# Adaptive-norm causal attention, expert-routed MLP, and gated feed-forward over sixteen batches

A Trainium2 kernel in raw Bass, and a series of changes to it. Each change is traced through the code, then its result is given.

The kernel runs three phases over 16 batches of 256 tokens, with each engine following its own program and counting semaphores ordering them. In phase one a software pipeline works on several batches at once: normalisation conditioned on a language index, projections, score maxima, a causal softmax, value products and an output projection into `side[1]`. The vector engine adds bias and residual into the single buffer `x1`, and the sync queue stores it to `x1_scratch` batch by batch. Phase two reads `x1_scratch` in 8 tiles of 512 tokens, applies a GELU layer and a second layer with per-batch expert columns, and writes `y_scratch`. Phase three runs the gated feed-forward layers with the weights in `ffn_w`, adds the residual and stores the output; `phase1_over` and `phase2_over` divide the phases.

## The inputs

The reference program's inputs, by name, type and shape:

~~~text
x: float32 [16, 256, 256]
itok_B_0_8: int32 [16]
itok_B_0_15: int32 [16]
L0_cond_W1: float32 [10, 256, 64]
L0_cond_b1: float32 [10, 64]
L0_cond_W2: float32 [10, 64, 256]
L0_cond_b2: float32 [10, 256]
L0_cond_gamma: float32 [10, 256]
L0_cond_beta: float32 [10, 256]
L0_attn_segment_pos: int32 [2, 512]
L0_attn_Wq: float32 [256, 256]
L0_attn_Wk: float32 [16, 256]
L0_attn_Wv: float32 [16, 256]
L0_attn_Wf: float32 [256, 256]
L0_attn_bf: float32 [256]
L0_cond2_fc1_w: float32 [1024, 256]
L0_cond2_fc1_b: float32 [1024]
L0_cond2_fc2_w: float32 [192, 1024]
L0_cond2_fc2_b: float32 [192]
L0_cond2_experts_w: float32 [16, 64, 1024]
L0_cond2_experts_b: float32 [16, 64]
L0_ffn_w1_w: float32 [1024, 256]
L0_ffn_w1_s: float32 [1024]
L0_ffn_w2_w: float32 [1024, 256]
L0_ffn_w2_s: float32 [1024]
L0_ffn_h1_w: float32 [1024, 1024]
L0_ffn_h1_s: float32 [1024]
L0_ffn_h2_w: float32 [1024, 1024]
L0_ffn_h2_s: float32 [1024]
L0_ffn_w3_w: float32 [256, 1024]
L0_ffn_w3_s: float32 [256]
~~~

## The kernel

This version passes the check below. Parts that the changes do not touch are left out, as marked.

~~~python
from contextlib import ExitStack
import numpy as np
import concourse.bass as bass
from concourse import mybir
F32 = mybir.dt.float32
F32R = mybir.dt.float32r
BF16 = mybir.dt.bfloat16
I32 = mybir.dt.int32
U32 = mybir.dt.uint32
ALU = mybir.AluOpType
ACT = mybir.ActivationFunctionType
AX = mybir.AxisListType
P = 128
B, T, D = 16, 256, 256
KD = D // P
NT = T // P
TOK = B * T
L, A = 10, 64
NH, HD = 16, 16
NP = NH // 2
SLOT = 64
HID = 1024
KH = HID // P
E, PART = 16, 64
SHARED = D - PART
EPS = 1e-5
QSCALE = HD ** -0.5
HEAD = 1
HEAD_STARTED = "xa_split expert_split y_ready yc_split out_ready unit_mm prod_ready act_ready y_stored c_act out_stored".split()
TW = 512
TILES = TOK // TW
BT = TW // T
W1_AT = 0
W2_AT = W1_AT + KD * HID
H1_AT = W2_AT + KD * HID
H2_AT = H1_AT + KH * HID
W3_AT = H2_AT + KH * HID
FFN_COLS = W3_AT + KH * D
LATE = (2, 5)
C_UNITS = 4 * KH + KD
FILLS = 6
UNITS = 2 * FILLS
CHECK = FFN_COLS // TILES
def max_fill(f):
    return (0, 4 * f, 4) if f < 2 else (1, 2 * (f - 2), 2)
def score_fill(f):
    if f in LATE:
        return 4 * LATE.index(f), 4, P, P
    return 2 * [0, 1, None, 2, 3][f], 2, 0, 0
def build(nc, x_t, x_tok, lang, expert, cond_w1, cond_w2, cond_vec, w_qv, w_k, w_f, b_f, ident_d, mask_d, sel_d,
          fc1_w, fc1_b, fc2_w, fc2_b, exp_w, exp_b, ffn_d, ffn_s, out_t):
    ctx = ExitStack()
    with ctx:
        def sb(name, shape, dt=F32, where=ctx):
            return where.enter_context(nc.sbuf_tensor(name, shape, dt))
        def sem(name):
            return ctx.enter_context(nc.semaphore(name))
        banks = [ctx.enter_context(nc.psum_tensor(f"bank{i}", [P, 512], F32)) for i in range(8)]
        ring, side, max_bank, score_bank = banks[0:2], banks[2:4], banks[4:6], banks[6:8]
        ffn_scratch = nc.dram_tensor("ffn_scratch", (P, FFN_COLS), F32).ap()
        x1_scratch = nc.dram_tensor("x1_scratch", (P, KD, TOK), F32).ap()
        y_scratch = nc.dram_tensor("y_scratch", (P, KD, TOK), F32).ap()
# ... lines 63 to 72 left out
        for name in """
# ... lines 74 to 78 left out
                score_mm exp_done masked early_mm early_out late_mm late_out
                pv_t_mm recip_done att_out att_t_mm att_t_out proj_mm x1_out resid_loaded x1_stored
                phase1_over phase2_over fc1_hi_made fc1_split fc2_loaded fc2_hi_made fc2_split
                xa_loaded xa_hi xa_split expert_loaded expert_hi expert_split bias_loaded
                unit_mm unit_act unit_dve raw_ready hi_ready act_ready y_hi y_ready y_stored
                bits_step bits_max bits_summed flag_ready
                yc_loaded yc_hi yc_split resid2_loaded sil_ready prod_ready c_mm c_act c_dve c_raw c_hi c_ready
                out_ready out_stored""".split():
            s[name] = sem(name)
        early = ExitStack()
# ... lines 89 to 162 left out
        block = ctx.enter_context(nc.Block())
        def is_first(n):
            return isinstance(n, int) and n == 0
        def is_second(n):
            return isinstance(n, int) and n == 1
# ... lines 168 to 176 left out
        def settle(eng, name):
            eng.sem_inc(s[name], 1)
        @block.sync
        def _(sp):
            def load_front(n):
                l = sp.value_load(lang[0:1, bass.ds(n, 1)], min_val=0, max_val=L - 1)
                if not is_first(n):
                    sp.wait_ge(s["adapted_mm"], n)
                sp.dma_start(xt[:, :, :], x_t[:, :, bass.ds(n * T, T)]).then_inc(s["front_loaded"], 16)
                sp.dma_start(w1c[:, :, :], cond_w1[bass.ds(l, 1)].rearrange("a p k h -> p (a k) h")).then_inc(s["front_loaded"], 16)
                sp.dma_start(w2c[:, :], cond_w2[bass.ds(l, 1)].rearrange("a p h -> p (a h)")).then_inc(s["front_loaded"], 16)
                if not is_first(n):
                    sp.wait_ge(s["u_out"], n)
                    sp.wait_ge(s["norm_t_out"], n)
# ... lines 191 to 193 left out
            def load_resid(b):
                if not is_first(b):
                    sp.wait_ge(s["x1_out"], KD * b)
                sp.dma_start(resid[:, :, :], x_t[:, :, bass.ds(b * T, T)]).then_inc(s["resid_loaded"], 16)
            def store_x1(b):
                sp.wait_ge(s["x1_out"], KD * (b + 1))
                sp.dma_start(x1_scratch[:, :, bass.ds(b * T, T)], x1[:, :, :]).then_inc(s["x1_stored"], 16)
            load_front(0)
            sp.dma_start(ident[:, :], ident_d).then_inc(s["const_loaded"], 16)
            sp.dma_start(wqv[:, :, :], w_qv).then_inc(s["const_loaded"], 16)
            sp.dma_start(wk[:, :, :], w_k).then_inc(s["const_loaded"], 16)
            sp.dma_start(wf[:, :, :], w_f).then_inc(s["const_loaded"], 16)
            sp.dma_start(bf[:, :], b_f).then_inc(s["const_loaded"], 16)
            sp.dma_start(mask[:, :, :], mask_d).then_inc(s["const_loaded"], 16)
            sp.dma_start(sel_raw[:, :], sel_d).then_inc(s["sel_loaded"], 16)
            load_resid(0)
            sp.dma_start(fc1_raw[:, :], fc1_w).then_inc(s["raw_loaded"], 16)
            sp.dma_start(fc1_bias[:, :], fc1_b).then_inc(s["raw_loaded"], 16)
            sp.dma_start(scales[:, :], ffn_s).then_inc(s["raw_loaded"], 16)
            load_front(1)
            sp.dma_start(ffn_scratch, ffn_d).then_inc(s["ffn_copied"], 16)
            sp.wait_ge(s["ffn_copied"], 16)
            sp.dma_start(ffn_w[:, :].bitcast(F32), ffn_scratch).then_inc(s["ffn_loaded"], 16)
            load_front(2)
            with sp.Fori(0, B - 3) as b:
                load_front(b + 3)
                store_x1(b)
                load_resid(b + 1)
            store_x1(B - 3)
            load_resid(B - 2)
            store_x1(B - 2)
            load_resid(B - 1)
            store_x1(B - 1)
            sp.wait_ge(s["x1_stored"], 16 * B)
            sp.wait_ge(s["phase1_over"], 4)
            sp.dma_start(xa[:, :, :], x1_scratch[:, :, 0:TW]).then_inc(s["xa_loaded"], 16)
            sp.dma_start(fc2_raw[:, :, :], fc2_w).then_inc(s["fc2_loaded"], 16)
            def load_expert(t):
                for j in range(BT):
                    e = sp.value_load(expert[0:1, bass.ds(t * BT + j, 1)], min_val=0, max_val=E - 1)
                    sp.dma_start(exp_raw[:, j], exp_w[bass.ds(e, 1)].rearrange("a p k h -> p (a k) h")).then_inc(s["expert_loaded"], 16)
                    sp.dma_start(fc2_bias[SHARED - P:P, 1 + j:2 + j], exp_b[bass.ds(e, 1)].rearrange("a p o -> p (a o)")).then_inc(s["bias_loaded"], 16)
            sp.dma_start(fc2_bias[:, 0:1], fc2_b[0]).then_inc(s["bias_loaded"], 16)
            for j in range(BT):
                sp.dma_start(fc2_bias[0:SHARED - P, 1 + j:2 + j], fc2_b[1, 0:SHARED - P]).then_inc(s["bias_loaded"], 16)
            def load_x(t):
                sp.wait_ge(s["xa_split"], HEAD + t)
                sp.dma_start(xa[:, :, :], x1_scratch[:, :, bass.ds(t * TW, TW)]).then_inc(s["xa_loaded"], 16)
            def cond2_tile(t, more):
                if not is_first(t):
                    sp.wait_ge(s["expert_split"], HEAD + BT * t)
                    sp.wait_ge(s["y_ready"], HEAD + (1 + BT) * t)
                    settle(sp, "sp_settled")
                load_expert(t)
                if more:
                    load_x(t + 1)
                sp.wait_ge(s["y_ready"], HEAD + (1 + BT) * (t + 1))
                sp.dma_start(y_scratch[:, :, bass.ds(t * TW, TW)], y[:, :, :]).then_inc(s["y_stored"], 16)
            with sp.Fori(0, TILES - 1) as t:
                cond2_tile(t, True)
            cond2_tile(TILES - 1, False)
            sp.wait_ge(s["y_stored"], HEAD + 16 * TILES)
            sp.wait_ge(s["phase2_over"], 4)
            def load_y(t):
                if not is_first(t):
                    sp.wait_ge(s["yc_split"], HEAD + t)
                sp.dma_start(yc[:, :, :], y_scratch[:, :, bass.ds(t * TW, TW)]).then_inc(s["yc_loaded"], 16)
            def ffn_tile(t, more):
                if not is_first(t):
                    sp.wait_ge(s["out_ready"], HEAD + KD * t)
                sp.dma_start(resid2[:, :, :], x1_scratch[:, :, bass.ds(t * TW, TW)]).then_inc(s["resid2_loaded"], 16)
                if more:
                    load_y(t + 1)
                sp.wait_ge(s["out_ready"], HEAD + KD * (t + 1))
                sp.dma_start(out_t[:, :, bass.ds(t * TW, TW)], outs[:, :, :]).then_inc(s["out_stored"], 16)
            load_y(0)
            with sp.Fori(0, TILES - 1) as t:
                ffn_tile(t, True)
            ffn_tile(TILES - 1, False)
            sp.wait_ge(s["out_stored"], HEAD + 16 * TILES)
        @block.gpsimd
        def _(pool):
            for name in HEAD_STARTED:
                pool.sem_inc(s[name], HEAD)
            nc.gpsimd.memset(q_parts[:, :, :, :], 0.0).then_inc(s["const_made"], 1)
# ... lines 279 to 288 left out
            def rstd_of(n):
                pool.wait_ge(s["veps_ready"], n + 1)
                if isinstance(n, int) and n == 0:
                    pool.wait_ge(s["const_made"], 6)
                nc.gpsimd.tensor_tensor(rstd[:, :], veps[:, :], half[:, :], ALU.pow).then_inc(s["rstd_ready"], 1)
            def high_again(n, t):
                pool.wait_ge(s["q_hi"], NT * n + t + 1)
                settle(pool, "pool_settled")
                nc.gpsimd.tensor_copy(q_parts[:, t, :, 2 * HD:3 * HD], q_parts[:, t, :, 0:HD]).then_inc(s["q_again"], 1)
            def move_keys(n, odd, late):
                pool.wait_ge(s["keys_low"], n + 1)
                pool.wait_ge(s["keys_out"], n + 1)
                if late:
                    pool.wait_ge(s["score_mm"], UNITS * (n - 1))
                settle(pool, "pool_settled")
                nc.gpsimd.tensor_copy(keys[odd][:, :], keys_new[:, :].bitcast(F32)).then_inc(s["keys_moved"], 1)
            def move_values(n, odd, late):
                pool.wait_ge(s["qv_out"], NT * (n + 1))
                if late:
                    pool.wait_ge(s["late_mm"], n - 1)
                settle(pool, "pool_settled")
                nc.gpsimd.tensor_copy(values[odd][:, :, :], values_new[:, :, :]).then_inc(s["values_moved"], 1)
            def causal(b, f):
                pool.wait_ge(s["exp_done"], UNITS * b + 2 * f + 2)
                settle(pool, "pool_settled")
                first = score_fill(f)[0]
                v = p1[:, first // 4] if f in LATE else p0[:, first // 2]
                v = v.rearrange("p a c t -> p (a c) t")[:, :, 0:P]
                nc.gpsimd.affine_select(out=v, in_=v, compare_op=ALU.is_ge, fill=0.0, base=0,
                                        pattern=[[0, v.shape[1]], [1, P]], channel_multiplier=-1).then_inc(s["masked"], 1)
            def iteration(b, odd, front, maxima, softmax, tail):
                if maxima:
                    move_keys(b + 1, 1 - odd, tail)
                if softmax:
                    causal(b, 0)
                if maxima:
                    move_values(b + 1, 1 - odd, tail)
                if front:
                    rstd_of(b + 2)
                if softmax:
                    for f in range(1, 4):
                        causal(b, f)
                if front:
                    high_again(b + 2, 0)
                if softmax:
                    causal(b, 4)
                    causal(b, 5)
                if front:
                    high_again(b + 2, 1)
# ... lines 338 to 344 left out
            with pool.Fori(0, TILES) as t:
                pool.wait_ge(s["expert_loaded"], 16 * BT * (t + 1))
                pool.wait_ge(s["unit_mm"], HEAD + (KH + KD) * t)
                settle(pool, "pool_settled")
                for j in range(BT):
                    nc.gpsimd.tensor_copy(fc2b_hi[:, :, j, SHARED - P:P], exp_raw[:, j]).then_inc(s["expert_hi"], 1)
                pool.wait_ge(s["expert_hi"], BT * (t + 1))
                for j in range(BT):
                    nc.gpsimd.tensor_tensor(fc2b_lo[:, :, j, SHARED - P:P], exp_raw[:, j], fc2b_hi[:, :, j, SHARED - P:P].bitcast(F32), ALU.subtract).then_inc(s["expert_split"], 1)
            pool.wait_ge(s["expert_split"], HEAD + BT * TILES)
            pool.sem_inc(s["phase2_over"], 1)
        @block.scalar
        def _(act):
            def hidden(n):
                act.wait_ge(s["hidden_mm"], n + 1)
                nc.scalar.activation(h_t[0:A, :], side[0][0:A, 0:T], ACT.Relu, bias=vec[0:A, 4:5]).then_inc(s["hidden_out"], 1)
            def affine(n):
                act.wait_ge(s["norm_t_mm"], n + 1)
                for k in range(KD):
                    last = nc.scalar.activation(norm_t[:, k, :], side[0][:, k * T:(k + 1) * T], ACT.Identity,
                                                bias=vec[:, 2 + k:3 + k], scale=vec[:, k:k + 1])
                last.then_inc(s["norm_t_out"], 1)
            def queries_out(n, odd, t, j):
                act.wait_ge(s["q_t_mm"], 4 * n + 2 * t + j + 1)
                nc.scalar.activation(q_t[odd][:, 4 * j:4 * (j + 1), t * P:(t + 1) * P], ring[j][:, :].rearrange("p (c t) -> p c t", c=4),
                                     ACT.Copy).then_inc(s["q_t_out"], 1)
            def exponential(b, u):
                act.wait_ge(s["score_mm"], UNITS * b + u + 1)
                f, par = u // 2, u % 2
                first = score_fill(f)[0]
                dst = p1[:, first // 4, par] if f in LATE else p0[:, first // 2, par]
                nc.scalar.activation(dst.rearrange("p c t -> p (c t)"), score_bank[par][:, :], ACT.Exp).then_inc(s["exp_done"], 1)
            def products_out(b, late):
                act.wait_ge(s["late_mm" if late else "early_mm"], b + 1)
                g = 2 if late else 0
                nc.scalar.activation(pv[:, g:g + 2, :], ring[0 if late else 1][:, :].rearrange("p (g t) -> p g t", g=2),
                                     ACT.Copy).then_inc(s["late_out" if late else "early_out"], 1)
            def attention_out(b):
                act.wait_ge(s["att_t_mm"], b + 1)
                nc.scalar.activation(att_t[:, :, :], side[1][:, :].rearrange("p (k t) -> p k t", k=KD), ACT.Copy).then_inc(s["att_t_out"], 1)
            def maxima_out(n, odd):
                act.wait_ge(s["max_t_mm"], n + 1)
                nc.scalar.activation(m_t[odd][:, :], side[0][:, 0:T], ACT.Copy).then_inc(s["max_t_out"], 1)
            def iteration(b, odd, front, maxima, softmax, tail):
                if maxima:
                    queries_out(b + 1, 1 - odd, 0, 0)
                    queries_out(b + 1, 1 - odd, 0, 1)
                if softmax:
                    exponential(b, 0)
                if front:
                    hidden(b + 2)
                if softmax:
                    exponential(b, 1)
                if tail:
                    products_out(b - 1, True)
                if softmax:
                    exponential(b, 2)
                    exponential(b, 3)
                if maxima:
                    queries_out(b + 1, 1 - odd, 1, 0)
                    queries_out(b + 1, 1 - odd, 1, 1)
                if softmax:
                    for u in range(4, 7):
                        exponential(b, u)
                if front:
                    affine(b + 2)
                if softmax:
                    exponential(b, 7)
                    products_out(b, False)
                if tail:
                    attention_out(b - 1)
                if softmax:
                    for u in range(8, UNITS):
                        exponential(b, u)
                if maxima:
                    maxima_out(b + 1, 1 - odd)
# ... lines 421 to 429 left out
            with act.Fori(0, TILES) as t:
                for m in range(KH):
                    act.wait_ge(s["unit_mm"], HEAD + (KH + KD) * t + m + 1)
                    if m >= 2:
                        act.wait_ge(s["act_ready"], HEAD + KH * t + m - 1)
                    else:
                        act.wait_ge(s["act_ready"], HEAD + KH * t)
                    nc.scalar.activation(g_raw[:, m % 2, :], banks[m % 6][:, :], ACT.Gelu, bias=fc1_bias[:, m:m + 1]).then_inc(s["raw_ready"], 1)
            act.wait_ge(s["raw_ready"], KH * TILES)
            act.sem_inc(s["phase2_over"], 1)
            act.wait_ge(s["phase2_over"], 4)
            with act.Fori(0, TILES) as t:
                for m in range(KH):
                    act.wait_ge(s["c_mm"], C_UNITS * t + 2 * m + 1)
                    if m >= 2:
                        act.wait_ge(s["prod_ready"], HEAD + KH * t + m - 1)
                    else:
                        act.wait_ge(s["prod_ready"], HEAD + KH * t)
                    nc.scalar.activation(sil[:, m % 2, :], banks[(2 * m) % 8][:, :], ACT.Silu, scale=SC_W1[:, m:m + 1]).then_inc(s["sil_ready"], 1)
                for layer in range(2):
                    for m in range(KH):
# ... lines 451 to 453 left out
                        sc = (SC_H1, SC_H2)[layer]
                        nc.scalar.activation(h_raw[:, m % 2, :], banks[g % 8][:, :], ACT.Gelu, scale=sc[:, m:m + 1]).then_inc(s["c_act"], 1)
        @block.vector
        def _(dve):
# ... lines 458 to 469 left out
            def normalise(n):
                dve.wait_ge(s["rstd_ready"], n + 1)
                for t in range(NT):
                    nc.vector.tensor_scalar(norm[:, t, :], u[:, t, :], moments[:, t, 0:1], rstd[:, t:t + 1],
                                            ALU.subtract, ALU.mult).then_inc(s["norm_ready"], 1)
            def keys_of(n):
                dve.wait_ge(s["keys_mm"], n + 1)
                if not is_first(n):
                    dve.wait_ge(s["keys_moved"], n)
                src = side[0]
# ... lines 480 to 483 left out
            def queries_of(n, t):
                dve.wait_ge(s["qv_mm"], NT * n + t + 1)
                if not is_first(n):
                    dve.wait_ge(s["values_moved"], n)
                src = side[t]
# ... lines 489 to 493 left out
                nc.vector.tensor_copy(values_new[:, t, 0:HD], src[:, D:D + HD]).then_inc(s["qv_out"], 1)
            def maximum(n, u):
                dve.wait_ge(s["max_mm"], UNITS * n + u + 1)
                t, first, pairs = max_fill(u // 2)
                nc.vector.tensor_reduce(neg_max[:, t, first:first + pairs, u % 2],
                                        max_bank[u % 2][:, :].rearrange("p (c k) -> p c k", c=pairs),
                                        AX.X, ALU.max, negate=True).then_inc(s["max_out"], 1)
            def split_maxima(b):
                dve.wait_ge(s["max_out"], UNITS * (b + 1))
                nm = neg_max[:, :, :, :].rearrange("p t c a -> p t (c a)")
                for half_ in range(2):
                    nc.vector.tensor_copy(m2[:, :, half_, 0:NH].bitcast(F32R), nm).then_inc(s["m2_hi"], 1)
                dve.wait_ge(s["m2_hi"], 2 * (b + 1))
                for half_ in range(2):
                    nc.vector.tensor_tensor(m2[:, :, half_, NH:2 * NH].bitcast(F32R), nm, m2[:, :, half_, 0:NH], ALU.subtract).then_inc(s["m2_ready"], 1)
            def attention(b, t):
                dve.wait_ge(s["pv_t_mm"], NT * b + t + 1)
                o = side[t][:, :].rearrange("p (h c) -> p h c", h=NH)
                nc.vector.reciprocal(recip[:, t, :], o[:, :, HD]).then_inc(s["recip_done"], 1)
                dve.wait_ge(s["recip_done"], NT * b + t + 1)
                nc.vector.tensor_tensor(att[:, t, :].rearrange("p (h c) -> p h c", h=NH), o[:, :, 0:HD],
                                        recip[:, t, :].rearrange("p (h c) -> p h c", c=1).broadcast_to([P, NH, HD]), ALU.mult).then_inc(s["att_out"], 1)
            def add_residual(b):
                dve.wait_ge(s["resid_loaded"], 16 * (b + 1))
                if not is_first(b):
                    dve.wait_ge(s["x1_stored"], 16 * b)
                dve.wait_ge(s["proj_mm"], b + 1)
                for m in range(KD):
                    nc.vector.scalar_tensor_tensor(out=x1[:, m, :], in0=side[1][:, m * T:(m + 1) * T], scalar=bf[:, m:m + 1], in1=resid[:, m, :],
                                                   op0=ALU.add, op1=ALU.add).then_inc(s["x1_out"], 1)
            def iteration(b, odd, front, maxima, softmax, tail):
                if maxima:
                    for u in range(4):
                        maximum(b + 1, u)
                if front:
                    add_adapted(b + 2)
                if maxima:
                    maximum(b + 1, 4)
                    maximum(b + 1, 5)
                if tail:
                    attention(b - 1, 0)
                if maxima:
                    maximum(b + 1, 6)
                if tail:
                    attention(b - 1, 1)
                if front:
                    normalise(b + 2)
                if maxima:
                    for u in range(7, 10):
                        maximum(b + 1, u)
                if front:
                    keys_of(b + 2)
                if maxima:
                    maximum(b + 1, 10)
                    maximum(b + 1, 11)
                    split_maxima(b + 1)
                if front:
                    queries_of(b + 2, 0)
                if tail:
                    add_residual(b - 1)
                if front:
                    queries_of(b + 2, 1)
            nc.vector.memset(h_t[A:A + 1, :], 1.0).then_inc(s["row_made"], 1)
            dve.wait_ge(s["front_loaded"], 80)
            dve.wait_ge(s["const_made"], 6)
            dve.wait_ge(s["const_loaded"], 96)
            add_adapted(0)
            normalise(0)
            keys_of(0)
            queries_of(0, 0)
            queries_of(0, 1)
            all_iterations(dve, iteration)
            dve.wait_ge(s["raw_loaded"], 48)
            nc.vector.tensor_copy(fc1_hi[:, :, :], fc1_raw[:, :].rearrange("p (k h) -> p k h", k=KD)).then_inc(s["fc1_hi_made"], 1)
            dve.wait_ge(s["fc1_hi_made"], 1)
            nc.vector.tensor_tensor(fc1_lo[:, :, :], fc1_raw[:, :].rearrange("p (k h) -> p k h", k=KD), fc1_hi[:, :, :].bitcast(F32),
                                    ALU.subtract).then_inc(s["fc1_split"], 1)
            attention(B - 1, 0)
            attention(B - 1, 1)
            add_residual(B - 1)
            dve.wait_ge(s["x1_out"], KD * B)
            dve.wait_ge(s["fc1_split"], 1)
            dve.sem_inc(s["phase1_over"], 1)
            dve.wait_ge(s["phase1_over"], 4)
            dve.wait_ge(s["x1_stored"], 16 * B)
            nc.vector.memset(bits[:, :], 0.0).then_inc(s["bits_step"], 1)
            dve.wait_ge(s["ffn_loaded"], 16)
            def split_x(t):
                dve.wait_ge(s["xa_loaded"], 16 * (t + 1))
                if not is_first(t):
                    dve.wait_ge(s["unit_mm"], HEAD + (KH + KD) * (t - 1) + KH)
                nc.vector.tensor_copy(xa_hi[:, :, :], xa[:, :, :]).then_inc(s["xa_hi"], 1)
                dve.wait_ge(s["xa_hi"], t + 1)
                nc.vector.tensor_tensor(xa_lo[:, :, :], xa[:, :, :], xa_hi[:, :, :].bitcast(F32), ALU.subtract).then_inc(s["xa_split"], 1)
            def cond2_tile(t, more):
                for m in range(KH):
                    dve.wait_ge(s["raw_ready"], KH * t + m + 1)
                    nc.vector.tensor_copy(g_hi[:, m, :], g_raw[:, m % 2, :]).then_inc(s["hi_ready"], 1)
                    dve.wait_ge(s["hi_ready"], KH * t + m + 1)
                    nc.vector.tensor_tensor(g_lo[:, m, :], g_raw[:, m % 2, :], g_hi[:, m, :].bitcast(F32), ALU.subtract).then_inc(s["act_ready"], 1)
                if more:
                    split_x(t + 1)
                dve.wait_ge(s["bits_step"], t + 1)
                nc.vector.tensor_tensor(bits[:, :], bits[:, :], ffn_w[:, bass.ds(t * CHECK, CHECK)].bitcast(U32), ALU.bitwise_or).then_inc(s["bits_step"], 1)
                dve.wait_ge(s["bias_loaded"], 16 * (1 + BT) + 16 * BT * (t + 1))
                if not is_first(t):
                    dve.wait_ge(s["y_stored"], HEAD + 16 * t)
                dve.wait_ge(s["unit_mm"], HEAD + (KH + KD) * t + KH + 1)
                nc.vector.tensor_scalar(y[:, 0, :], banks[6][:, :], fc2_bias[:, 0:1], None, ALU.add).then_inc(s["y_ready"], 1)
                dve.wait_ge(s["unit_mm"], HEAD + (KH + KD) * t + KH + 2)
                for j in range(BT):
                    nc.vector.tensor_scalar(y[:, 1, j * T:(j + 1) * T], banks[7][:, j * T:(j + 1) * T], fc2_bias[:, 1 + j:2 + j], None, ALU.add).then_inc(s["y_ready"], 1)
            def split_fc2():
                dve.wait_ge(s["fc2_loaded"], 16)
# ... lines 608 to 627 left out
            nc.vector.tensor_copy(low_count[:, :], banks[2][0:1, 0:1]).then_inc(s["flag_ready"], 1)
            dve.wait_ge(s["y_ready"], HEAD + 3 * TILES)
            dve.wait_ge(s["flag_ready"], 1)
            dve.sem_inc(s["phase2_over"], 1)
            dve.wait_ge(s["phase2_over"], 4)
            def split(dst_hi, dst_lo, src, done):
                nc.vector.tensor_copy(dst_hi, src).then_inc(s["c_hi"], 1)
                dve.wait_ge(s["c_hi"], done + 1)
                nc.vector.tensor_tensor(dst_lo, src, dst_hi.bitcast(F32), ALU.subtract).then_inc(s["c_ready"], 1)
            def split_y(t):
                dve.wait_ge(s["yc_loaded"], 16 * (t + 1))
                if not is_first(t):
                    dve.wait_ge(s["c_mm"], C_UNITS * (t - 1) + 2 * KH)
                nc.vector.tensor_copy(yc_hi[:, :, :], yc[:, :, :]).then_inc(s["yc_hi"], 1)
                dve.wait_ge(s["yc_hi"], t + 1)
                nc.vector.tensor_tensor(yc_lo[:, :, :], yc[:, :, :], yc_hi[:, :, :].bitcast(F32), ALU.subtract).then_inc(s["yc_split"], 1)
            def ffn_tile(t, more):
                for m in range(KH):
# ... lines 646 to 649 left out
                    nc.vector.scalar_tensor_tensor(out=h_raw[:, m % 2, :], in0=banks[(2 * m + 1) % 8][:, :], scalar=SC_W2[:, m:m + 1],
                                                   in1=sil[:, m % 2, :], op0=ALU.mult, op1=ALU.mult).then_inc(s["prod_ready"], 1)
                    dve.wait_ge(s["prod_ready"], HEAD + KH * t + m + 1)
                    split(h_hi[0][:, m, :], h_lo[0][:, m, :], h_raw[:, m % 2, :], 3 * KH * t + m)
                for layer in range(2):
                    for m in range(KH):
                        dve.wait_ge(s["c_act"], HEAD + 2 * KH * t + layer * KH + m + 1)
                        split(h_hi[1 - layer][:, m, :], h_lo[1 - layer][:, m, :], h_raw[:, m % 2, :], 3 * KH * t + (1 + layer) * KH + m)
                    if layer == 0 and more:
                        split_y(t + 1)
                dve.wait_ge(s["resid2_loaded"], 16 * (t + 1))
                if not is_first(t):
                    dve.wait_ge(s["out_stored"], HEAD + 16 * t)
                for m in range(KD):
                    dve.wait_ge(s["c_mm"], C_UNITS * t + 4 * KH + m + 1)
                    nc.vector.scalar_tensor_tensor(out=outs[:, m, :], in0=banks[6 + m][:, :], scalar=SC_W3[:, m:m + 1], in1=resid2[:, m, :],
                                                   op0=ALU.mult, op1=ALU.add).then_inc(s["out_ready"], 1)
            split_y(0)
            with dve.Fori(0, TILES - 1) as t:
# ... lines 669 to 671 left out
        def _(pe):
            mm = nc.tensor.matmul
            def half_rows(par):
                return slice(SLOT * par, SLOT * (par + 1))
# ... lines 676 to 684 left out
            def adapter_out(n):
                pe.wait_ge(s["hidden_out"], n + 1)
                if not is_first(n):
                    pe.wait_ge(s["qv_out"], NT * n)
                for t in range(NT):
                    last = mm(side[1][:, t * D:(t + 1) * D], h_t[:, t * P:(t + 1) * P], w2c[:, :], start=True, stop=True)
                last.then_inc(s["adapted_mm"], 1)
            def norm_transposed(n, tail):
                pe.wait_ge(s["norm_ready"], NT * (n + 1))
                if tail:
                    pe.wait_ge(s["att_out"], NT * (n - 3) + 1)
                for k in range(KD):
                    for t in range(NT):
                        last = nc.tensor.transpose(side[0][:, k * T + t * P:k * T + (t + 1) * P], norm[:, t, k * P:(k + 1) * P], ident[:, :])
                last.then_inc(s["norm_t_mm"], 1)
            def project_keys(n):
                pe.wait_ge(s["norm_t_out"], n + 1)
                for k in range(KD):
                    last = mm(side[0][:, 0:T], wk[:, k, :], norm_t[:, k, :], start=k == 0, stop=k == KD - 1)
                last.then_inc(s["keys_mm"], 1)
            def project_queries(n, t, tail):
                if t == 0:
                    pe.wait_ge(s["keys_out"], n + 1)
                elif tail:
                    pe.wait_ge(s["x1_out"], KD * (n - 2))
                for k in range(KD):
                    last = mm(side[t][:, 0:D + HD], norm_t[:, k, t * P:(t + 1) * P], wqv[:, k, :], start=k == 0, stop=k == KD - 1)
                last.then_inc(s["qv_mm"], 1)
# ... lines 713 to 751 left out
            def scores(b, odd, u):
                if u == 0:
                    pe.wait_ge(s["max_t_out"], b + 1)
                if u >= 2 or not is_first(b):
                    pe.wait_ge(s["exp_done"], UNITS * b + u - 1)
                first, pairs, k0, q0 = score_fill(u // 2)
# ... lines 758 to 767 left out
            def products(b, odd, late, maxima):
# ... lines 769 to 775 left out
                else:
                    pe.wait_ge(s["early_out"], b)
                if not late:
                    pe.wait_ge(s["values_moved"], b + 1)
                dst = ring[0 if late else 1]
# ... lines 781 to 796 left out
                    if front:
                        pe.wait_ge(s["hidden_out"], b + 4)
                    else:
                        pe.wait_ge(s["max_t_out"], B - 1)
                        pe.wait_ge(s["att_out"], NT * (b - 1) + 1)
                elif front:
                    pe.wait_ge(s["u_out"], b + 4)
                else:
                    pe.wait_ge(s["qv_out"], NT * B)
                    pe.wait_ge(s["x1_out"], KD * b)
                for g in range(4):
                    last = nc.tensor.transpose(side[t][:, g * P:(g + 1) * P], pv[:, g, t * P:(t + 1) * P], ident[:, :])
                last.then_inc(s["pv_t_mm"], 1)
            def attention_transposed(b):
                pe.wait_ge(s["att_out"], NT * (b + 1))
                for k in range(KD):
                    for t in range(NT):
                        last = nc.tensor.transpose(side[1][:, k * T + t * P:k * T + (t + 1) * P], att[:, t, k * P:(k + 1) * P], ident[:, :])
                last.then_inc(s["att_t_mm"], 1)
            def project_out(b):
                pe.wait_ge(s["att_t_out"], b + 1)
                for m in range(KD):
                    for k in range(KD):
                        last = mm(side[1][:, m * T:(m + 1) * T], wf[:, k, m * P:(m + 1) * P], att_t[:, k, :], start=k == 0, stop=k == KD - 1)
                last.then_inc(s["proj_mm"], 1)
            def iteration(b, odd, front, maxima, softmax, tail):
                other = 1 - odd
                if maxima:
                    queries_transposed(b + 1, 0, 0, tail)
                    queries_transposed(b + 1, 0, 1, tail)
                if softmax:
                    scores(b, odd, 0)
                if front:
                    adapter_in(b + 2)
                if softmax:
                    scores(b, odd, 1)
                if maxima:
                    for u in range(3):
                        max_scores(b + 1, other, u)
                if tail:
                    products(b - 1, other, True, maxima)
                if softmax:
                    scores(b, odd, 2)
                if maxima:
                    max_scores(b + 1, other, 3)
                if front:
                    adapter_out(b + 2)
                if softmax:
                    scores(b, odd, 3)
# ... lines 846 to 891 left out
                    project_out(b - 1)
                if softmax:
                    scores(b, odd, 11)
                if maxima:
                    maxima_transposed(b + 1, front)
                if front:
                    project_queries(b + 2, 1, tail)
            pe.wait_ge(s["const_loaded"], 96)
            pe.wait_ge(s["const_made"], 6)
            pe.wait_ge(s["sel_made"], 2)
            pe.wait_ge(s["row_made"], 1)
            adapter_in(0)
            adapter_out(0)
            norm_transposed(0, False)
            project_keys(0)
            project_queries(0, 0, False)
            project_queries(0, 1, False)
            all_iterations(pe, iteration)
            products(B - 1, 1, True, False)
            products_transposed(B - 1, 0, False)
            products_transposed(B - 1, 1, False)
            attention_transposed(B - 1)
            project_out(B - 1)
            pe.wait_ge(s["late_mm"], B)
            pe.wait_ge(s["proj_mm"], B)
            pe.sem_inc(s["phase1_over"], 1)
            pe.wait_ge(s["phase1_over"], 4)
            with pe.Fori(0, TILES) as t:
                pe.wait_ge(s["xa_split"], HEAD + t + 1)
                for m in range(KH):
                    if m >= 6:
                        pe.wait_ge(s["raw_ready"], KH * t + m - 5)
                    cols = slice(m * P, (m + 1) * P)
                    passes = [(w, v, k) for w, v in ((fc1_hi, xa_hi), (fc1_hi, xa_lo), (fc1_lo, xa_hi)) for k in range(KD)]
                    for i, (w, v, k) in enumerate(passes):
                        last = mm(banks[m % 6][:, :], w[:, k, cols], v[:, k, :], start=i == 0, stop=i == len(passes) - 1)
                    last.then_inc(s["unit_mm"], 1)
                pe.wait_ge(s["y_ready"], HEAD + (1 + BT) * t)
                pe.wait_ge(s["fc2_split"], 1 + BT)
                for k in range(KH):
                    pe.wait_ge(s["act_ready"], HEAD + KH * t + k + 1)
                    for i, (w, v) in enumerate(((fc2a_hi, g_hi), (fc2a_hi, g_lo), (fc2a_lo, g_hi))):
                        last = mm(banks[6][:, :], w[:, k, :], v[:, k, :], start=k == 0 and i == 0, stop=k == KH - 1 and i == 2)
                last.then_inc(s["unit_mm"], 1)
                pe.wait_ge(s["expert_split"], HEAD + BT * (t + 1))
                for j in range(BT):
                    for k in range(KH):
                        for i, (w, v) in enumerate(((fc2b_hi, g_hi), (fc2b_hi, g_lo), (fc2b_lo, g_hi))):
                            last = mm(banks[7][:, j * T:(j + 1) * T], w[:, k, j, :], v[:, k, j * T:(j + 1) * T],
                                      start=k == 0 and i == 0, stop=k == KH - 1 and i == 2)
                last.then_inc(s["unit_mm"], 1)
            pe.wait_ge(s["bits_max"], 1)
            mm(banks[2][0:1, 0:1], low_bits[:, :], ones[:, :], start=True, stop=True).then_inc(s["bits_summed"], 1)
# ... lines 945 to 947 left out
            def ffn(dt):
                def w_at(at, k, width, m):
                    w = ffn_w[:, at + k * width + m * P:at + k * width + (m + 1) * P]
                    return w if dt is F32R else w.bitcast(dt)
                def v_at(v, k):
                    return v[:, k, :] if dt is F32R else v[:, k, :].bitcast(dt)
                def unit(t, bank, at, width, m, hi, lo, tiles, ready):
                    for k in range(tiles):
                        if ready is not None and m == 0:
                            pe.wait_ge(s["c_ready"], ready + k + 1)
                        for i, v in enumerate((hi, lo)):
                            last = mm(bank, w_at(at, k, width, m), v_at(v, k), start=k == 0 and i == 0, stop=k == tiles - 1 and i == 1)
                    last.then_inc(s["c_mm"], 1)
                with pe.Fori(0, TILES) as t:
                    pe.wait_ge(s["yc_split"], HEAD + t + 1)
                    for m in range(KH):
                        if m >= 4:
                            pe.wait_ge(s["sil_ready"], KH * t + m - 3)
                        elif m == 3:
                            pe.wait_ge(s["out_ready"], HEAD + KD * t)
                        unit(t, banks[(2 * m) % 8][:, :], W1_AT, HID, m, yc_hi, yc_lo, KD, None)
                        if m >= 4:
                            pe.wait_ge(s["prod_ready"], HEAD + KH * t + m - 3)
                        unit(t, banks[(2 * m + 1) % 8][:, :], W2_AT, HID, m, yc_hi, yc_lo, KD, None)
                    for layer, at in enumerate((H1_AT, H2_AT)):
                        for m in range(KH):
                            if layer == 0:
                                pe.wait_ge(s["prod_ready"], HEAD + KH * t + 5 + m // 2)
                            else:
                                pe.wait_ge(s["c_act"], HEAD + 2 * KH * t + m + 1)
                            unit(t, banks[m][:, :], at, HID, m, h_hi[layer], h_lo[layer], KH, 3 * KH * t + layer * KH)
                    for m in range(KD):
                        pe.wait_ge(s["c_act"], HEAD + 2 * KH * t + KH + 6 + m + 1)
                        unit(t, banks[6 + m][:, :], W3_AT, D, m, h_hi[0], h_lo[0], KH, 3 * KH * t + 2 * KH)
            with pe.register("low_bits_found") as found:
# ... lines 983 to 987 left out
def tiles(a):
    a = np.ascontiguousarray(a)
    return np.ascontiguousarray(a.reshape(-1, P, a.shape[-1]).transpose(1, 0, 2))
def kernel(**inputs):
# ... lines 992 to 1035 left out
    for name, v in a.items():
        v = np.ascontiguousarray(v)
        arrays[f"in_{name}"] = v
        args[name] = nc.dram_tensor(f"in_{name}", v.shape, mybir.dt.from_np(v.dtype), kind="ExternalInput").ap()
    out_t = nc.dram_tensor("out_t", (P, KD, TOK), F32, kind="ExternalOutput").ap()
# ... lines 1041 to 1045 left out
~~~

## The check

Each version is built for the chip and then run in the instruction-level simulator with its race detector on. The run must end, and the outputs must be finite and agree with the reference within bounds. A version can fail by a data race (a PSUM bank conflict among them), a semaphore race, a deadlock, NaN or inf, wrong values, a read of memory that it has not written, or a refusal by the build. The simulator fills memory that was never written with NaN and refuses most reads of bytes that still belong to an earlier tile.

## Change 1, to the kernel above

~~~diff
--- before.py
+++ after.py
@@ -517,8 +517,8 @@
                 dve.wait_ge(s["resid_loaded"], 16 * (b + 1))
                 if not is_first(b):
                     dve.wait_ge(s["x1_stored"], 16 * b)
-                dve.wait_ge(s["proj_mm"], b + 1)
                 for m in range(KD):
+                    dve.wait_ge(s["proj_mm"], KD * b + m + 1)
                     nc.vector.scalar_tensor_tensor(out=x1[:, m, :], in0=side[1][:, m * T:(m + 1) * T], scalar=bf[:, m:m + 1], in1=resid[:, m, :],
                                                    op0=ALU.add, op1=ALU.add).then_inc(s["x1_out"], 1)
             def iteration(b, odd, front, maxima, softmax, tail):
@@ -575,7 +575,6 @@
             dve.wait_ge(s["fc1_split"], 1)
             dve.sem_inc(s["phase1_over"], 1)
             dve.wait_ge(s["phase1_over"], 4)
-            dve.wait_ge(s["x1_stored"], 16 * B)
             nc.vector.memset(bits[:, :], 0.0).then_inc(s["bits_step"], 1)
             dve.wait_ge(s["ffn_loaded"], 16)
             def split_x(t):
@@ -818,7 +817,7 @@
                 for m in range(KD):
                     for k in range(KD):
                         last = mm(side[1][:, m * T:(m + 1) * T], wf[:, k, m * P:(m + 1) * P], att_t[:, k, :], start=k == 0, stop=k == KD - 1)
-                last.then_inc(s["proj_mm"], 1)
+                    last.then_inc(s["proj_mm"], 1)
             def iteration(b, odd, front, maxima, softmax, tail):
                 other = 1 - odd
                 if maxima:
@@ -913,7 +912,7 @@
             attention_transposed(B - 1)
             project_out(B - 1)
             pe.wait_ge(s["late_mm"], B)
-            pe.wait_ge(s["proj_mm"], B)
+            pe.wait_ge(s["proj_mm"], KD * B)
             pe.sem_inc(s["phase1_over"], 1)
             pe.wait_ge(s["phase1_over"], 4)
             with pe.Fori(0, TILES) as t:
~~~

The change makes `project_out` raise `proj_mm` once per `m`, has `add_residual` wait for each half separately, rescales the final PE wait, and drops the vector engine's `x1_stored` wait before the memset of `bits`. Two things are to be checked: whether the vector engine's read of one half of `side[1]` never meets a PE write to that bank, and whether `bits` shares no bytes with an `x1` still being stored.

`side` is `banks[2:4]`, so `side[1]` is bank 3: 512 fp32 columns, 2048 bytes per partition. `project_out` issues four matmuls into it on 128 partitions, two for columns 0:256 and then two for 256:512. With the increment inside the `m` loop, the second matmul raises `proj_mm` to `KD * b + 1`, and PE goes on to the other half with no wait between. For `b = 0` and `m = 0`, `dve.wait_ge(s["proj_mm"], KD * b + m + 1)` asks for 1, so DVE may read columns 0:256 while the third and fourth matmuls write the same bank. No line orders them. The Trainium skill's PSUM page says that two engines on one bank and quadrant collide even at disjoint columns, so separate halves protect nothing.

The last PE wait fits: 16 batches of 2 give `KD * B` = 32. Without the `x1_stored` wait the vector engine has waited for only 16 * 15 = 240 of 256, so the memset of `bits` is not ordered after the last store. That second gap lies behind `phase1_over`; the bank conflict arises inside phase one and is met first.

Verdict: it fails with a data race.

Result: the version failed with a data race.

~~~text
PsumBankConflict: PSUM bank conflict (core 0): DVE READ(bank3) and the earlier PE WRITE(bank3) both use PSUM bank 3, partitions 0-31, and nothing orders them: the earlier instruction is PE instruction #385 and engine DVE is only synchronized with PE instructions through #383. Two engines may not access one 2048-byte PSUM bank within the same 32-partition quadrant at the same time, reads included and whether or not their bytes overlap (here partitions 0-127 on PE and 0-127 on DVE): the bank is one single-ported RAM per partition and the hardware does not arbitrate. On trn2 the NEFF runs to completion and NRT reports TRAINIUM_NC_ERROR_TYPE_PSUM_COLLISION (NRT_EXEC_COMPLETED_WITH_ERR, code 1004), a colliding read can return corrupted data and a colliding Activation or DVE write is mostly dropped; measured for every pairing of a PE write, an Activation read or write and a DVE read or write in one block, clean across quadrants and across banks. Order the two with a semaphore wait, or put them on different banks. (neuron-cc's scheduler fences such pairs, in a pass concourse does not run; Tile serializes the accesses to each PSUM bank.)
[cut]
~~~

## Change 2, to the kernel above

~~~diff
--- before.py
+++ after.py
@@ -26,7 +26,7 @@
 EPS = 1e-5
 QSCALE = HD ** -0.5
 HEAD = 1
-HEAD_STARTED = "xa_split expert_split y_ready yc_split out_ready unit_mm prod_ready act_ready y_stored c_act out_stored".split()
+HEAD_STARTED = "xa_split expert_split y_ready yc_split out_ready unit_mm prod_ready act_ready y_stored x1_stored c_act out_stored".split()
 TW = 512
 TILES = TOK // TW
 BT = TW // T
@@ -224,7 +224,7 @@
             store_x1(B - 2)
             load_resid(B - 1)
             store_x1(B - 1)
-            sp.wait_ge(s["x1_stored"], 16 * B)
+            sp.wait_ge(s["x1_stored"], HEAD + 16 * B)
             sp.wait_ge(s["phase1_over"], 4)
             sp.dma_start(xa[:, :, :], x1_scratch[:, :, 0:TW]).then_inc(s["xa_loaded"], 16)
             sp.dma_start(fc2_raw[:, :, :], fc2_w).then_inc(s["fc2_loaded"], 16)
@@ -575,7 +575,7 @@
             dve.wait_ge(s["fc1_split"], 1)
             dve.sem_inc(s["phase1_over"], 1)
             dve.wait_ge(s["phase1_over"], 4)
-            dve.wait_ge(s["x1_stored"], 16 * B)
+            dve.wait_ge(s["x1_stored"], HEAD + 16 * B)
             nc.vector.memset(bits[:, :], 0.0).then_inc(s["bits_step"], 1)
             dve.wait_ge(s["ffn_loaded"], 16)
             def split_x(t):
~~~

The change adds `x1_stored` to `HEAD_STARTED`, so that gpsimd raises it by `HEAD`, and adds `HEAD` to the two waits for `16 * B` on it. Two things are to be checked: whether the unchanged wait for `16 * b` in `add_residual` still holds back writes to `x1` until the previous store is complete, and whether `HEAD + 16 * B` is reached exactly when all `B` stores have landed.

The sync queue issues `store_x1(b)` and then `load_resid(b + 1)`, both over 128 partitions. `add_residual(b)` first waits on `dve.wait_ge(s["resid_loaded"], 16 * (b + 1))`, then on `16 * b` of `x1_stored`. Since 1 + 16 * (b - 1) + 15 = 16 * b, the second wait alone would open with one engine of store b - 1 outstanding. The Trainium skill's DMA page says that 128 partitions use all 16 engines, that each consumes its ring in order, and that an engine's increment lands only after its earlier writes. Load b sits behind store b - 1 on every ring, and load b + 1 waits for `x1_out` from `add_residual(b)`, so the full `resid_loaded` count proves that store b - 1 is finished.

The loop issues 13 stores and three follow it: 16 stores of 16 give 256. `pool.sem_inc(s[name], HEAD)` stands behind no wait and adds 1. The total is 257, equal to `HEAD + 16 * B`, and nothing printed adds more. Both waits therefore open, and only with the last engine's increment, so neither the `xa` load nor the memset of `bits` meets a store in flight.

Verdict: it passes the check.

Result: the version passed the check.

## Change 3, to the kernel above

~~~diff
--- before.py
+++ after.py
@@ -26,7 +26,7 @@
 EPS = 1e-5
 QSCALE = HD ** -0.5
 HEAD = 1
-HEAD_STARTED = "xa_split expert_split y_ready yc_split out_ready unit_mm prod_ready act_ready y_stored c_act out_stored".split()
+HEAD_STARTED = "xa_split expert_split y_ready yc_split out_ready unit_mm prod_ready act_ready y_stored x1_stored c_act out_stored".split()
 TW = 512
 TILES = TOK // TW
 BT = TW // T
~~~

The change adds `x1_stored` to `HEAD_STARTED`, so that gpsimd raises it by `HEAD`, and leaves every wait on it at its old value. Two things are to be checked: whether `16 * b` in `add_residual` still means that the previous store has finished reading `x1`, and whether `16 * B` on the sync queue still means that the last store has landed before `xa` is loaded from `x1_scratch`.

`add_residual(b)` waits for `resid_loaded` at `16 * (b + 1)` before it looks at `x1_stored`. `load_resid(b)` is issued behind `store_x1(b - 1)` on the sync queue, both over 128 partitions. By the Trainium skill's DMA page each uses all 16 engines, an engine's increment lands only after its earlier writes, and only the full 16 means that all data has landed. The complete `resid_loaded` count thus covers store b - 1, and `x1` is not overwritten early.

`sp.wait_ge(s["x1_stored"], 16 * B)` asks for 256. gpsimd adds 1 and stores 0 to 14 add 240, which makes 241 before `store_x1(B - 1)`. Fifteen of that store's sixteen increments bring 256, so the wait can open with one engine unfinished; the full count is 257. No later load of `resid` stands behind this store to cover it.

The next load names columns `0:TW`, batches 0 and 1, so on a chip that load would fetch landed data; the wait can still open part-way through a DMA, a semaphore race. The vector engine's `16 * B` has the same gap, but stands behind its `phase1_over` wait, while sync's directly follows the store.

Verdict: it fails with a semaphore race.

Result: the version failed with a semaphore race.

~~~text
SemaphoreRace: SP (I-242) waits for semaphore $157 x1_stored >= 256, which can be met part-way through SP (I-240) (incremented it to 257): on hardware the wait may pass before all of it has landed.
~~~

## Change 4, on top of change 2

~~~diff
--- before.py
+++ after.py
@@ -515,8 +515,7 @@
                                         recip[:, t, :].rearrange("p (h c) -> p h c", c=1).broadcast_to([P, NH, HD]), ALU.mult).then_inc(s["att_out"], 1)
             def add_residual(b):
                 dve.wait_ge(s["resid_loaded"], 16 * (b + 1))
-                if not is_first(b):
-                    dve.wait_ge(s["x1_stored"], 16 * b)
+                dve.wait_ge(s["x1_stored"], HEAD + 16 * b)
                 dve.wait_ge(s["proj_mm"], b + 1)
                 for m in range(KD):
                     nc.vector.scalar_tensor_tensor(out=x1[:, m, :], in0=side[1][:, m * T:(m + 1) * T], scalar=bf[:, m:m + 1], in1=resid[:, m, :],
~~~

The change makes `add_residual` wait on `x1_stored` in every iteration, the first included, and raises the awaited value from `16 * b` to `HEAD + 16 * b`. Two things are to be checked: whether gpsimd's increment alone lets the first iteration pass its wait, and whether `HEAD + 16 * b` is reached only by the complete stores of the previous `b` batches, none of which depends on the waiting `add_residual`.

For `b = 0` the new line asks for `HEAD + 16 * 0` = 1. gpsimd's program opens with `pool.sem_inc(s[name], HEAD)` over `HEAD_STARTED`, which in the version it starts from contains `x1_stored`, and no wait precedes that loop. `store_x1(0)` cannot supply the 1, because it waits for `x1_out` at `KD` = 2, which `add_residual(0)` raises. The increment from gpsimd alone opens the first wait, and it depends on nothing.

For later `b` the wait asks for 1 + 16 * b. gpsimd gives 1 and stores 0 to b - 1 give 16 each, so the value needs every increment of those b stores. Store b cannot fill in for a missing one: it waits for `KD * (b + 1)` on `x1_out`, and before `add_residual(b)` writes, only 2 * b increments exist. For b = 15 the value is 241, gpsimd's 1 and exactly 15 whole stores.

There is no circle either. `store_x1(b - 1)` needs `x1_out` at `KD * b`, raised entirely by `add_residual` calls 0 to b - 1, which precede the waiting one on the vector engine. What stands ahead of that store on the sync queue also stands ahead of `load_resid(b)`, for which `add_residual(b)` already waited before the change. Each wait is reached, and `x1` is rewritten only after its previous store has ended.

Verdict: it passes the check.

Result: the version passed the check.
